# A change to a kernel

A Trainium2 kernel in raw Bass. Each change is traced through the code before it is run; then its result is given, and at the end why.

## The inputs

From the reference program:

~~~python
kernel_name = 'mk_adaln_attn_ffn_d1_seqx_r4_9fc849'
~~~

The reference program's inputs, by name, type and shape:

~~~text
x: float32 [8, 512, 256]
itok_B_0_7: int32 [8]
L0_cond_weight: float32 [8, 256, 256]
L0_cond_bias: float32 [8, 256]
L0_attn_W_Q: float32 [256, 256]
L0_attn_W_K: float32 [256, 256]
L0_attn_W_V: float32 [256, 256]
L0_attn_W_o: float32 [256, 256]
L0_cond2_wi: float32 [1024, 256]
L0_cond2_wo: float32 [256, 1024]
L0_cond2_common_wi_a: float32 [16, 256]
L0_cond2_common_wi_b: float32 [1024, 16]
L0_cond2_common_wo_a: float32 [16, 1024]
L0_cond2_common_wo_b: float32 [256, 16]
L0_cond2_experts_wi_a: float32 [8, 16, 256]
L0_cond2_experts_wi_b: float32 [8, 1024, 16]
L0_cond2_experts_wo_a: float32 [8, 16, 1024]
L0_cond2_experts_wo_b: float32 [8, 256, 16]
L0_ffn_w1: float32 [8, 256, 512]
L0_ffn_b1: float32 [8, 512]
L0_ffn_w2: float32 [8, 512, 512]
L0_ffn_b2: float32 [8, 512]
L0_ffn_w3: float32 [8, 512, 256]
L0_ffn_b3: float32 [8, 256]
L0_ffn_gate_w: float32 [256, 8]
L0_ffn_gate_b: float32 [8]
~~~

## The kernel

This version passes the check below. Parts that the changes do not touch are left out, as marked.

~~~python
from contextlib import ExitStack
import concourse.bass as bass
from concourse import mybir
F32 = mybir.dt.float32
F32R = mybir.dt.float32r
BF16 = mybir.dt.bfloat16
I32 = mybir.dt.int32
U32 = mybir.dt.uint32
ALU = mybir.AluOpType
ACT = mybir.ActivationFunctionType
AX = mybir.AxisListType
P = 128
B, S, D = 8, 512, 256
KD = D // P
TB = S // P
HEADS, DH = 16, 16
STRIP = 64
HC = HEADS * STRIP // P
PART = 32
F = 1024
KF = F // P
R = 16
RANK = 2 * R
COPIES = 4
LORA_LOADS, LORA_HIGHS, LORA_LOWS = 4, 6, 4
BASE_PIECES = 8
NE = 8
H = 512
KH = H // P
NT = B * TB
ROW = D + NE
AHEAD = 4
HIT_GROUP = NT // 4
TILES = (2 * B * S + NE * (P - 1)) // P
assert TILES % 2
TW = TILES + TILES % 2
ROUTE_REST = 3900
BIG = 1.0e30
W1_AT, W2_AT, W3_AT = 0, KD * H, KD * H + KH * H
W_ALL = W3_AT + KH * D
W_PIECE = 512
W_PIECES = W_ALL // W_PIECE
W_OPENING = (0, 10)
W_STEPS = (2, 8, 14, 19, 23, 28)
W_SLOTS = 3
RUN_AT = 2 * NT + NE
PV_BANK = 6
UNITS = TB * HEADS
PAIR = 2
T_LAG, PV_LAG = 1, 2
INV_LAG, RT_LAG, NORM_LAG = 1, 2, 3
STEPS = UNITS // PAIR + NORM_LAG
def units_at(step):
    def units(n):
        return range(PAIR * n, PAIR * n + PAIR) if 0 <= PAIR * n < UNITS else ()
    def tile(n):
        per = HEADS // PAIR
        return n // per if 0 <= n < UNITS // PAIR and n % per == per - 1 else None
    def quad(n):
        return range(PAIR * (n - 1), PAIR * (n + 1)) if n % 2 and 0 < PAIR * n < UNITS else ()
    return (units(step), units(step - T_LAG), quad(step - PV_LAG),
            tile(step - INV_LAG), tile(step - RT_LAG), tile(step - NORM_LAG))
PT_SLOTS = 6
BEHIND = PT_SLOTS - 4 + KD
def place_of(h):
    k, a, c = h // 8, h // 4 % 2, h % 4
    return 8 * k + 2 * c + a
HID_EARLY = 4
H_PIECES = 4
FILLERS = ([(("hid", j), k) for j in range(HID_EARLY, KF) for k in range(KD)] +
           [(("x1", t2), 0) for t2 in range(TB // 2)] + [(("low_o", 0), 0)] +
           [(("h", t), piece) for t in range(TB) for piece in range(H_PIECES)] +
           [(("next", o), k) for o in range(KD) for k in range(KD)] +
           [(("ht", k), 0) for k in range(KD)] + [(("gate", 0), 0), (("softmax", 0), 0)])
def filler_at(step, feeds, leads):
    name, piece = FILLERS[step]
    if name is None or not (leads if name[0] == "next" else feeds):
        return None, 0
    return name, piece
def opening(attends, feeds):
    quads = [[(w, 4 * c + pair) for pair in range(4)] for c in range(KD) for w in ("qs", "ks")]
    order = [] if feeds else [("cond", o) for o in range(KD)]
    order += [("q", 0), ("k", 0), ("x1t", 0), ("x1t", 1), ("q", 1), ("k", 1), ("v", 0)]
    order += quads[0] + [("low_i", 0)] + quads[1] + [("hid", 0), ("v", 1)] + quads[2] + [("hid", 1)] + quads[3]
    order += [("hid", j) for j in range(2, HID_EARLY)]
    ours = ("cond", "q", "k", "v", "qs", "ks")
    return [n for n in order if (attends if n[0] in ours else feeds)]
# ... lines 88 to 95 left out
    def take(name, kind):
        bank = rings[kind][turn[kind] % len(rings[kind])]
        turn[kind] += 1
        plan[name] = (bank, uses[bank])
        uses[bank] += 1
    for name in opening(attends, feeds):
        take(name, "linear")
    for step in range(STEPS):
# ... lines 104 to 123 left out
    def __init__(self, b):
        first, end, last = (isinstance(b, int) and b == i for i in (0, B - 1, B))
        self.n = b
        self.b = None if last else b
        self.p = None if first else b - 1
        self.leads = not end and not last
        self.plan = (Round.first_plan if first else Round.end_plan if end else Round.last_plan if last
                     else Round.full_plan)
        self.opening = opening(not last, not first)
    def filler(self, step):
        return filler_at(step, self.p is not None, self.leads)
    def start(self, i, more=0):
        if isinstance(self.n, int) and self.n == 0:
            return more
        if isinstance(self.n, int) and self.n == B:
            return Round.total(i) - Round.last_uses[i] + more
        return self.n * Round.full_uses[i] + (Round.first_uses[i] - Round.full_uses[i] + more)
    @staticmethod
    def total(i):
        return Round.first_uses[i] + (B - 2) * Round.full_uses[i] + Round.end_uses[i] + Round.last_uses[i]
def build_kernel(nc, xT, x_cond_w, x_cond_b, itok, wq, wk, wv, wo, wi_t, wo_t, lora_at, lora_wb, lora_ao, lora_bo,
                 gate_w, gate_b, w_all, b1, b2, b3, ident, maskd, tri, sel, iota_r, iota_t,
                 tok, thr, out):
    hrows = nc.dram_tensor("hrows", [B * S, ROW], F32, kind="Internal").ap()
    wsplit = nc.dram_tensor("wsplit", [NE, P, 2, W_ALL], F32, kind="Internal").ap()
# ... lines 149 to 151 left out
    with outer:
        def sb(name, shape, dt, ctx=outer):
            return ctx.enter_context(nc.sbuf_tensor(name, shape, dt))
        def sem(name):
            return outer.enter_context(nc.semaphore(name))
        bank = [outer.enter_context(nc.psum_tensor(f"bank{i}", [P, 512], F32)) for i in range(8)]
# ... lines 158 to 210 left out
        at_raw = sb("at_raw", [P, KD, RANK], F32, part_a)
        at_cat = sb("at_cat", [P, KD, COPIES, RANK], F32R, part_a)
        with ExitStack() as shared:
            wb_raw = sb("wb_raw", [COPIES * RANK, F], F32, shared)
        wb = sb("wb", [COPIES * RANK, F], F32R, part_a)
        ao_raw = sb("ao_raw", [P, KF, RANK], F32, part_a)
        ao_cat = sb("ao_cat", [P, KF, COPIES, RANK], F32R, part_a)
        with ExitStack() as shared:
            bo_raw = sb("bo_raw", [COPIES * RANK, D], F32, shared)
        bo = sb("bo", [COPIES * RANK, D], F32R, part_a)
        with ExitStack() as shared:
            wb_top = sb("wb_top", [COPIES * RANK, F], F32R, shared)
# ... lines 223 to 233 left out
            bo_top = sb("bo_top", [COPIES * RANK, D], F32R, shared)
# ... lines 235 to 318 left out
        free = [sem(f"bank{i}_drained") for i in range(8)]
# ... lines 320 to 328 left out
        s_lora_high = sem("s_lora_high")
# ... lines 330 to 334 left out
        s_lora = sem("s_lora")
        s_x1out = sem("s_x1out")
# ... lines 337 to 381 left out
        N_CONST, N_MID, N_RC = 5, 5, 5
        BX, BT1, BT2, BL1, BL2, BL3 = 0, 1, 2, 3, 4, 5
        block = outer.enter_context(nc.Block())
        def filled(eng, name, rd):
            i, k = rd.plan[name]
            eng.wait_ge(full[i], rd.start(i, k + 1))
        def drained(eng, name, rd):
            i, k = rd.plan[name]
            eng.wait_ge(free[i], rd.start(i, k + 2))
        def vacant(eng, name, rd, after=()):
            least = {rd.plan[name][0]: rd.plan[name][1] + 1}
            for other in after:
                i, k = rd.plan[other]
                least[i] = max(least.get(i, 0), k + 2)
            for i, v in least.items():
                eng.wait_ge(free[i], rd.start(i, v))
        def at(name, rd):
            return bank[rd.plan[name][0]]
        def done(ins, name, rd):
            ins.then_inc(full[rd.plan[name][0]], 1)
        def taken(ins, name, rd):
            ins.then_inc(free[rd.plan[name][0]], 1)
        def base_piece(n):
            if n < BASE_PIECES // 2:
                cols = slice(n % 2 * 512, (n % 2 + 1) * 512)
                return wi_high[:, n // 2, cols], wi_low[:, n // 2, cols], wi_raw[:, n // 2, cols]
            rows = slice(2 * (n - BASE_PIECES // 2), 2 * (n - BASE_PIECES // 2) + 2)
            return tuple(w[:, rows, :].rearrange("p j d -> p (j d)") for w in (wf_high, wf_low, wf_raw))
        def on_act(t):
            return t % 4 == 3 or (t % 2 == 1 and t >= 2 * HEADS)
        before_b = [Round.total(i) for i in range(8)]
        PRE_BANK, ID_BANK = 0, 1
        LEAD_BANKS = (3, 7)
# ... lines 415 to 417 left out
        def _(sp):
# ... lines 419 to 421 left out
            def expert_of(b):
                return sp.value_load(itok_sb[0:1, bass.ds(b, 1)], min_val=0, max_val=NE - 1)
            def load_in(b, e):
                sp.dma_start(x_in[:, :, :], xT[bass.ds(b, 1), :, :, :].rearrange("o p k t -> (o p) k t")
                             ).then_inc(s_in, 16)
                sp.dma_start(wc_sb[:, :, :], x_cond_w[bass.ds(e, 1), :, :, :].rearrange("o p k t -> (o p) k t")
                             ).then_inc(s_in, 16)
                sp.dma_start(bc_sb[:, :], x_cond_b[bass.ds(e, 1), :, :].rearrange("o p k -> (o p) k")
                             ).then_inc(s_in, 16)
            def load_lora(e):
                sp.dma_start(at_raw[:, :, :], lora_at[bass.ds(e, 1), :, :, :].rearrange("o p k r -> (o p) k r")
                             ).then_inc(s_lora, 16)
                sp.dma_start(wb_raw[:, :], lora_wb[bass.ds(e, 1), :, :].rearrange("o r n -> (o r) n")
                             ).then_inc(s_lora, 16)
                sp.dma_start(ao_raw[:, :, :], lora_ao[bass.ds(e, 1), :, :, :].rearrange("o p k r -> (o p) k r")
                             ).then_inc(s_lora, 16)
                sp.dma_start(bo_raw[:, :], lora_bo[bass.ds(e, 1), :, :].rearrange("o r n -> (o r) n")
                             ).then_inc(s_lora, 16)
            def load_res(b):
                sp.dma_start(x_res[:, :, :], xT[bass.ds(b, 1), :, :, :].rearrange("o p k t -> (o p) k t")
                             ).then_inc(s_xres, 16)
            def value(rd, name, more):
                i, k = rd.plan[name]
                v = rd.start(i, k + more)
                return v if isinstance(v, int) else sp.snap(v)
            def wait_for(rd, sems, names, values):
                for name, v in zip(names, values):
                    sp.wait_ge(sems[rd.plan[name][0]], v)
                    sp.sem_inc(s_tick, 1)
# ... lines 451 to 453 left out
            x1s = [("x1", t2) for t2 in range(TB // 2)]
            def turn(rd, last=False):
                if rd.b is not None:
                    if not last:
                        b1_ = rd.b + 1 if isinstance(rd.b, int) else sp.snap(rd.b + 1)
                        e_next = expert_of(b1_)
                        if rd.p is None:
                            v_read = value(rd, conds[-1], 1)
                            v_cond = [value(rd, n, 2) for n in conds]
                        else:
                            v_led = [(i, sp.snap(rd.start(i)), sp.snap(rd.start(i, 1))) for i in LEAD_BANKS]
                    if rd.p is not None:
                        e = expert_of(rd.b)
                if rd.p is not None:
                    p = rd.p if isinstance(rd.p, int) else sp.snap(rd.p)
                    v_hdone = rd.p + 1 if isinstance(rd.p, int) else rd.b
                    v_x1t = [value(rd, n, 2) for n in x1ts]
                    v_h = [value(rd, n, 1) for n in hs]
                    v_x1 = [value(rd, n, 2) for n in x1s]
                if rd.b is not None and not last:
                    if rd.p is None:
                        wait_for(rd, full, conds[-1:], [v_read])
                        wait_for(rd, free, conds, v_cond)
                    else:
                        for i, v_full, v_free in v_led:
                            sp.wait_ge(full[i], v_full)
                            sp.sem_inc(s_tick, 1)
                            sp.wait_ge(free[i], v_free)
                            sp.sem_inc(s_tick, 1)
                    load_in(b1_, e_next)
                if rd.p is not None:
                    if rd.b is not None:
                        wait_for(rd, free, x1ts, v_x1t)
                        load_res(rd.b)
                    wait_for(rd, free, x1s, v_x1)
                    sp.dma_start(out[bass.ds(p, 1), :, :].rearrange("o (t p) d -> p (o t) d", p=P),
                                 x1_sb[:, :, :]).then_inc(s_x1out, 16)
                    if rd.b is not None:
                        wait_for(rd, full, hs, v_h)
                        load_lora(e)
                    sp.wait_ge(s_hdone, v_hdone)
                    sp.sem_inc(s_tick, 1)
                    sp.dma_start(hrows[bass.ds(p * S, S), :].rearrange("(t p) d -> p t d", p=P),
                                 h_sb[:, :, :]).then_inc(s_hout, 16)
# ... lines 498 to 515 left out
            turn(Round(B))
            sp.wait_ge(s_x1out, 16 * B + 1)
            sp.wait_ge(s_hout, 16 * B + 1)
            for i in range(8):
                sp.wait_ge(full[i], before_b[i])
                sp.wait_ge(free[i], before_b[i] + 1)
            sp.dma_start(tri_f[:, :], tri).then_inc(s_rconst, 16)
            sp.dma_start(iota_r_sb[:, :], iota_r).then_inc(s_rconst, 16)
# ... lines 524 to 547 left out
        def _(pe):
            for i in range(8):
                pe.sem_inc(free[i], 1)
            def mm(*a, **k):
                return nc.tensor.matmul(*a, **k)
            def product(rd, n, piece=None):
# ... lines 554 to 556 left out
                b, p = rd.b, rd.p
                def dst():
                    return at(n, rd)
                if what in ("cond", "next"):
                    if piece in (None, 0):
                        if m == 0:
                            pe.wait_ge(s_in, b * 48 + (48 if what == "cond" else 96))
                        vacant(pe, n, rd)
                    for k in range(KD) if piece is None else (piece,):
                        ins = mm(dst()[:, :], wc_sb[:, k, m * P:(m + 1) * P], x_in[:, k, :],
                                 start=(k == 0), stop=(k == KD - 1))
                    if piece not in (None, KD - 1):
                        return
                elif what in ("q", "k"):
                    if n == ("q", 0) and p is not None:
                        for i in LEAD_BANKS:
                            pe.wait_ge(free[i], rd.start(i, 1))
                    vacant(pe, n, rd, [("cond", o) for o in range(KD)] if n == ("q", 0) and p is None else ())
                    if p is None and m == 0:
                        pe.wait_ge(s_prep, 1 if what == "q" else 2)
                    w_high, w_low = (wq_high, wq_low) if what == "q" else (wk_high, wk_low)
                    for k in range(KD):
                        for w, x in ((w_high, cond_high), (w_high, cond_low), (w_low, cond_high)):
                            ins = mm(dst()[:, :], w[:, k, m * P:(m + 1) * P], x[:, k, :],
                                     start=(k == 0 and w is w_high and x is cond_high), stop=(k == KD - 1 and w is w_low))
                elif what == "v":
                    vacant(pe, n, rd)
                    if p is None and m == 0:
                        pe.wait_ge(s_prep, 3)
# ... lines 586 to 623 left out
                elif what == "x1t":
                    if m == 0:
                        pe.wait_ge(free[PV_BANK], rd.start(PV_BANK, 1))
                    vacant(pe, n, rd)
                    for k in range(KD):
# ... lines 629 to 750 left out
            pe.wait_ge(s_rconst, 16 * N_RC)
            pe.wait_ge(free[PRE_BANK], before_b[PRE_BANK] + 1)
            mm(bank[PRE_BANK][:, 0:NT * NE], tri_sb[:, :], hots[:, :, :].rearrange("p t e -> p (t e)"),
               start=True, stop=False, skip_group_check=True)
# ... lines 755 to 759 left out
            ins.then_inc(full[PRE_BANK], 1)
            pe.wait_ge(free[ID_BANK], before_b[ID_BANK] + 1)
            for n in range(2 * NT // HIT_GROUP):
                pe.wait_ge(s_hit_r, n + 1)
# ... lines 764 to 771 left out
            def places(j):
                pe.load(s_regs, slots[0:1, bass.ds(j, 1), :].rearrange("p o d -> p (o d)"))
                return [pe.snap(reg, min_val=0, max_val=W_SLOTS - 1) for reg in s_regs[:3]]
            def place_of_tile(j):
                return pe.value_load(slots[0:1, j, 0:1], min_val=0, max_val=W_SLOTS - 1)
            def loads_until(j):
                return pe.value_load(nwait[0:1, bass.ds(j, 1)], min_val=16, max_val=16 * NE)
            def up(i, j):
                return before_c[i] + 1 + j
            def x_trans(j, buffer):
                pe.wait_ge(s_xg, 16 * j + 16)
                pe.wait_ge(free[BX], up(BX, j))
                for k in range(KD):
                    ins = nc.tensor.transpose(bank[BX][:, k * P:(k + 1) * P],
                                              xg[:, buffer, k * P:(k + 1) * P], id_f[:, :])
                ins.then_inc(full[BX], 1)
            def g_trans(j, g, s_g, bt):
                pe.wait_ge(s_g, j + 1)
                pe.wait_ge(free[bt], up(bt, j))
                for k in range(KH):
                    ins = nc.tensor.transpose(bank[bt][:, k * P:(k + 1) * P], g[:, k * P:(k + 1) * P], id_f[:, :])
                ins.then_inc(full[bt], 1)
            def dense(dst, high, low, where, first, width, ks):
                for k in range(ks):
                    cols = slice(first + k * width, first + (k + 1) * width)
                    w_h, w_l = (wst[:, bass.ds(where, 1), part, cols].rearrange("p o n -> p (o n)") for part in (0, 1))
                    mm(dst, high[:, k, :], w_h, start=(k == 0), stop=False)
                    mm(dst, high[:, k, :], w_l, start=False, stop=False)
                    ins = mm(dst, low[:, k, :], w_h, start=False, stop=(k == ks - 1))
                return ins
            def layer1(j, where, v_w):
                pe.wait_ge(s_w, v_w)
                pe.sem_inc(s_tick, 1)
                pe.wait_ge(free[BX], up(BX, j) + 1)
                dense(bank[BL1][:, :], xgt_high, xgt_low, where, W1_AT, H, KD).then_inc(full[BL1], 1)
            def layer2(j, where):
                pe.wait_ge(free[BT1], up(BT1, j) + 1)
                dense(bank[BL2][:, :], g1t_high, g1t_low, where, W2_AT, H, KH).then_inc(full[BL2], 1)
            def layer3(j, where):
                pe.wait_ge(free[BT2], up(BT2, j) + 1)
                pe.wait_ge(free[BL3], up(BL3, j))
                dense(bank[BL3][:, 0:D], g2t_high, g2t_low, where, W3_AT, D, KH).then_inc(full[BL3], 1)
            def step(p, has, buffer):
# ... lines 815 to 831 left out
            def some(j):
                return 0 <= j < TILES
# ... lines 834 to 844 left out
        def _(act):
            act.sem_inc(s_x1out, 1)
            def cast(b, n):
                act.wait_ge(s_wpiece, b * (16 * W_PIECES) + 16 * (n + 1))
                nc.scalar.copy(w_high[:, :], w_rest[:, :]).then_inc(s_whigh, 1)
            def take(rd, n, piece=None):
                what, m = n
                b, p = rd.b, rd.p
                if what == "cond" or what == "next" and piece == KD - 1:
                    if m == 0:
                        act.wait_ge(s_in, b * 48 + (48 if what == "cond" else 96))
                    filled(act, n, rd)
                    nc.scalar.activation(cond_high[:, m, :], at(n, rd)[:, :], ACT.Identity, bias=bc_sb[:, m:m + 1]
                                         ).then_inc(s_cond_high, 1)
                    return
                elif what in ("q", "k"):
                    filled(act, n, rd)
                    nc.scalar.copy(parts[:, m, 0 if what == "q" else 2, :], at(n, rd)[:, :]).then_inc(s_hi, 1)
                    return
                elif what == "v":
                    filled(act, n, rd)
                    v_ps = at(n, rd)[:, :].rearrange("p (q a c d) -> p q a c d", a=2, c=4, d=DH)
                    v_to = v_sb[:, 2 * m:2 * m + 2, :, :, :].rearrange("p t (k a c) s d -> p (t k) a c s d", a=2, c=4)
                    for half in range(2):
                        ins = nc.scalar.copy(v_to[:, :, half, :, half, :], v_ps[:, :, half, :, :])
                elif what in ("qs", "ks") and m % 2 == 0:
                    filled(act, n, rd)
                    ins = nc.scalar.copy((q_sb if what == "qs" else k_sb)[:, m, :], at(n, rd)[:, :])
                elif what == "x1t":
                    drained(act, n, rd)
                    nc.scalar.copy(x_high[:, m, :], x1t[:, m, :]).then_inc(s_x_high, 1)
                    return
                elif what == "low_i":
                    filled(act, n, rd)
                    nc.scalar.activation(low_i[:, :], at(n, rd)[:, :], ACT.Identity, scale=2.0
                                         ).then_inc(s_low_high, 1)
                    return
                elif what == "low_o":
                    filled(act, n, rd)
                    nc.scalar.activation(low_o[:, :], at(n, rd)[:, :], ACT.Identity, scale=2.0).then_inc(s_low_high, 1)
                    return
                elif what == "hid" and piece in (None, KD - 1):
                    filled(act, n, rd)
                    nc.scalar.activation(hid_high[:, m, :], at(n, rd)[:, :], ACT.Relu).then_inc(s_hid_high, 1)
                    return
                elif what == "ht" and m == 1:
                    filled(act, n, rd)
                    ins = nc.scalar.copy(ht_sb[:, 1, :], at(n, rd)[:, :])
                elif what == "gate":
                    act.wait_ge(s_gneg, p + 1)
                    nc.scalar.activation(gexp[:, :, :], gexp[:, :, :], ACT.Exp).then_inc(s_gexp, 1)
                    return
                elif what == "x1":
                    if m == 0:
                        act.wait_ge(s_x1out, p * 16 + 1)
                    filled(act, n, rd)
                    ins = nc.scalar.copy(x1_sb[:, 2 * m:2 * m + 2, :].rearrange("p t d -> p (t d)"), at(n, rd)[:, :])
                else:
                    return
                taken(ins, n, rd)
            def lora_high(p):
                act.wait_ge(s_lora, 16 * LORA_LOADS * (p + 1))
                nc.scalar.copy(at_cat[:, :, :, :], at_raw[:, :, :].unsqueeze(2).to_broadcast([P, KD, COPIES, RANK])
                               ).then_inc(s_lora_high, 1)
                rest = slice(3 * RANK, COPIES * RANK)
                nc.scalar.copy(wb_top[rest, :], wb_raw[rest, :]).then_inc(s_lora_high, 1)
                nc.scalar.copy(wb[0:3 * RANK, :], wb_raw[0:3 * RANK, :]).then_inc(s_lora_high, 1)
                nc.scalar.copy(ao_cat[:, :, :, :], ao_raw[:, :, :].unsqueeze(2).to_broadcast([P, KF, COPIES, RANK])
                               ).then_inc(s_lora_high, 1)
                act.wait_ge(s_x1out, p * 16 + 1)
                nc.scalar.copy(bo_top[rest, :], bo_raw[rest, :]).then_inc(s_lora_high, 1)
                nc.scalar.copy(bo[0:3 * RANK, :], bo_raw[0:3 * RANK, :]).then_inc(s_lora_high, 1)
            def turn(rd):
                b, p = rd.b, rd.p
                if p is not None:
                    lora_high(p)
                for n in rd.opening:
                    if p is None and n == ("q", 0):
                        act.wait_ge(s_const, 16 * N_CONST)
                        nc.scalar.copy(id_b[:, :], id_f[:, :])
                        nc.scalar.copy(mask_b[:, :], mask_f[:, :]).then_inc(s_idb, 1)
                        act.wait_ge(s_vzero, 1)
                        nc.scalar.activation(wq_high[:, :, :], wq_raw[:, :, :], ACT.Identity, scale=DH ** -0.5
                                             ).then_inc(s_prep_high, 1)
                        nc.scalar.copy(wk_high[:, :, :], wk_raw[:, :, :]).then_inc(s_prep_high, 1)
                        nc.scalar.copy(wv_high[:, :, :], wv_raw[:, :, :]).then_inc(s_prep_high, 1)
                    if p is None and n == ("qs", 0):
                        act.wait_ge(s_sel_f, 16)
                        nc.scalar.copy(sel_sb[:, :, :], sel_f[:, :, :]).then_inc(s_sel, 1)
                    take(rd, n)
                    if b is not None and rd.opening.index(n) in W_OPENING:
                        cast(b, W_OPENING.index(rd.opening.index(n)))
                for step in range(STEPS):
                    n_fill, piece = rd.filler(step)
                    if b is None:
                        if n_fill is not None:
                            take(rd, n_fill, piece)
                        continue
                    ss, ts, _, _, rt, _ = units_at(step)
                    for s in ss:
                        i, h = divmod(s, HEADS)
                        n = ("s", s)
                        act.wait_ge(s_max, b * UNITS + (s + 1))
                        if h == 0 and i >= 2:
                            act.wait_ge(s_rrep, b * TB + (i - 1))
                        taken(nc.scalar.activation(probs[:, s % 4, 0:(i + 1) * P], at(n, rd)[:, 0:(i + 1) * P], ACT.Exp,
                                                   bias=nmax[:, s % 8:s % 8 + 1], accum_out=rsum[:, i % 2, place_of(h):place_of(h) + 1]),
                              n, rd)
                    for t in ts:
                        if on_act(t):
                            n = ("t", t)
                            w = (t // HEADS + 1) * P
                            filled(act, n, rd)
                            taken(nc.scalar.copy(probs_t[:, t % PT_SLOTS, 0:w], at(n, rd)[:, 0:w]), n, rd)
                    if step in W_STEPS:
                        cast(b, len(W_OPENING) + W_STEPS.index(step))
                    if p is None and step < BASE_PIECES:
                        if step == 0:
                            act.wait_ge(s_mid, 16 * N_MID)
                        high, _, raw = base_piece(step)
                        nc.scalar.copy(high, raw).then_inc(s_base_high, 1)
                    if rt is not None:
                        n = ("rt", rt)
                        filled(act, n, rd)
                        if rt > 0:
                            drained(act, ("pv", rt - 1), rd)
                        taken(nc.scalar.copy(rt_sb[:, :], at(n, rd)[:, 0:D]), n, rd)
                    if n_fill is not None:
                        take(rd, n_fill, piece)
            turn(Round(0))
            for b in range(1, B - 1):
                turn(Round(b))
            turn(Round(B - 1))
            turn(Round(B))
            def gelu(j, z, g, s_z, s_g):
                act.wait_ge(s_z, j + 1)
                nc.scalar.activation(g[:, :], z[:, :], ACT.Gelu).then_inc(s_g, 1)
            def fl(i, j):
                return before_b[i] + (1 if i == PRE_BANK else 0) + 1 + j
            def high(j, i, dst, n, s_high):
                act.wait_ge(full[i], fl(i, j))
                nc.scalar.copy(dst[:, :, :].rearrange("p k t -> p (k t)"), bank[i][:, 0:n]).then_inc(s_high, 1)
            def step(p, has):
                if has(p):
                    gelu(p, z1, g1, s_z1, s_g1)
                if has(p + 1):
                    high(p + 1, BX, xgt_high, D, s_xh)
                if has(p - 1):
                    gelu(p - 1, z2, g2, s_z2, s_g2)
                if has(p):
                    high(p, BT1, g1t_high, H, s_g1h)
                if has(p - 1):
                    high(p - 1, BT2, g2t_high, H, s_g2h)
            def some(j):
                return 0 <= j < TILES
# ... lines 1000 to 1004 left out
                step(p, some)
        @block.vector
        def _(dve):
            V = nc.vector
            dve.sem_inc(s_hout, 1)
            def low_part(rd, n):
                what, m = n
                p = rd.p
                if what == "x1t":
                    dve.wait_ge(s_x_high, p * KD + (m + 1))
                    V.tensor_tensor(x_low[:, m, :], x1t[:, m, :], x_high[:, m, :].bitcast(F32), ALU.subtract
                                    ).then_inc(s_x_low, 1)
            def lora_low(p):
                rest = slice(3 * RANK, COPIES * RANK)
                parts_of = ((at_cat[:, :, 2, :], at_raw[:, :, :], at_cat[:, :, 0, :]),
                            (wb[rest, :], wb_raw[rest, :], wb_top[rest, :]),
                            (ao_cat[:, :, 2, :], ao_raw[:, :, :], ao_cat[:, :, 0, :]),
                            (bo[rest, :], bo_raw[rest, :], bo_top[rest, :]))
                for highs, (low, raw, high) in zip((1, 3, 4, 6), parts_of):
                    dve.wait_ge(s_lora_high, p * LORA_HIGHS + highs)
                    V.tensor_tensor(low, raw, high.bitcast(F32), ALU.subtract).then_inc(s_lora_low, 1)
            def take(rd, n, piece=None):
                what, m = n
                b, p = rd.b, rd.p
                if what == "cond" or what == "next" and piece == KD - 1:
                    dve.wait_ge(s_cond_high, (b if what == "cond" else b + 1) * KD + (m + 1))
                    ins = V.scalar_tensor_tensor(cond_low[:, m, :], at(n, rd)[:, :], bc_sb[:, m:m + 1],
                                                 cond_high[:, m, :].bitcast(F32), ALU.add, ALU.subtract)
                elif what in ("q", "k"):
                    slot = 0 if what == "q" else 2
                    dve.wait_ge(s_hi, b * (2 * KD) + (2 * m + slot // 2 + 1))
# ... lines 1036 to 1056 left out
                elif what == "hid" and piece in (None, KD - 1):
                    dve.wait_ge(s_hid_high, p * KF + (m + 1))
                    ins = V.scalar_tensor_tensor(hid_low[:, m, :], at(n, rd)[:, :], 0.0,
                                                 hid_high[:, m, :].bitcast(F32), ALU.max, ALU.subtract)
# ... lines 1061 to 1079 left out
                elif what == "softmax":
                    dve.wait_ge(s_gexp, p + 1)
                    V.tensor_reduce(gsum[:, :], gexp[:, :, :], AX.X, ALU.add).then_inc(s_gchain, 1)
                    dve.wait_ge(s_gchain, p * 3 + 2)
                    V.reciprocal(ginv[:, :], gsum[:, :]).then_inc(s_gchain, 1)
                    dve.wait_ge(s_gchain, p * 3 + 3)
                    V.tensor_tensor(h_sb[:, :, D:ROW], gexp[:, :, :], ginv[:, :].unsqueeze(2).to_broadcast([P, TB, NE]),
                                    ALU.mult).then_inc(s_hdone, 1)
                    return
                else:
                    return
                taken(ins, n, rd)
            def turn(rd):
                b, p = rd.b, rd.p
                if p is not None:
                    lora_low(p)
                for before, n in zip([None] + rd.opening, rd.opening + [None]):
                    if p is None and n == ("q", 0):
                        for w, (low, raw, high) in enumerate(((wq_low, wq_raw, wq_high), (wk_low, wk_raw, wk_high),
                                                              (wv_low, wv_raw, wv_high))):
                            dve.wait_ge(s_prep_high, w + 1)
                            V.scalar_tensor_tensor(low[:, :, :], raw[:, :, :], DH ** -0.5 if w == 0 else 1.0,
                                                   high[:, :, :].bitcast(F32), ALU.mult, ALU.subtract).then_inc(s_prep, 1)
                    if n == ("low_i", 0):
                        low_part(rd, before)
                    if n is not None:
                        take(rd, n)
                    if before is not None and n != ("low_i", 0):
                        low_part(rd, before)
                for step in range(STEPS):
                    n_fill, piece = rd.filler(step - 1) if step > 0 else (None, 0)
                    if b is None:
                        if n_fill is not None:
                            take(rd, n_fill, piece)
                        continue
                    ss, ts, _, inv, _, norm = units_at(step)
                    for s in ss:
                        n = ("s", s)
                        filled(dve, n, rd)
                        V.tensor_reduce(nmax[:, s % 8:s % 8 + 1], at(n, rd)[:, 0:(s // HEADS + 1) * P], AX.X, ALU.max,
                                        negate=True).then_inc(s_max, 1)
                    if norm is not None:
                        n = ("pv", norm)
                        drained(dve, ("rt", norm), rd)
                        filled(dve, n, rd)
                        taken(V.tensor_tensor(ot_sb[:, :, norm * P:(norm + 1) * P],
                                              at(n, rd)[:, 0:D].rearrange("p (k t) -> p k t", k=KD),
                                              rt_sb[:, :].rearrange("p (k t) -> p k t", k=KD), ALU.mult), n, rd)
                    for t in ts:
                        if not on_act(t):
                            n = ("t", t)
                            w = (t // HEADS + 1) * P
                            filled(dve, n, rd)
                            taken(V.tensor_copy(probs_t[:, t % PT_SLOTS, 0:w], at(n, rd)[:, 0:w]), n, rd)
                    if n_fill is not None:
                        take(rd, n_fill, piece)
                    if p is None and 0 < step <= BASE_PIECES:
                        high, low, raw = base_piece(step - 1)
                        dve.wait_ge(s_base_high, step)
                        V.tensor_tensor(low, raw, high.bitcast(F32), ALU.subtract).then_inc(s_base_low, 1)
                    if inv is not None:
                        drained(dve, ("s", inv * HEADS + HEADS - 1), rd)
                        V.reciprocal(rinv[:, :], rsum[:, inv % 2, :]).then_inc(s_chain, 1)
                        dve.wait_ge(s_chain, b * TB + (inv + 1))
                        V.tensor_copy(rrep[:, :].rearrange("p (h d) -> p h d", d=DH),
                                      rinv[:, :].unsqueeze(2).to_broadcast([P, HEADS, DH])).then_inc(s_rrep, 1)
                if p is not None:
                    take(rd, *rd.filler(STEPS - 1))
            turn(Round(0))
            for b in range(1, B - 1):
                turn(Round(b))
# ... lines 1151 to 1153 left out
            def link(ins):
                links[0] += 1
                ins.then_inc(s_rchain, 1)
                dve.wait_ge(s_rchain, links[0])
            def over_e(ap):
                return ap.unsqueeze(2).to_broadcast([P, NT, NE])
            for i in range(8):
                dve.wait_ge(full[i], before_b[i])
                dve.wait_ge(free[i], before_b[i] + 1)
            dve.wait_ge(s_rconst, 16 * N_RC)
            link(V.memset(ones_b[:, :], 1.0))
# ... lines 1165 to 1190 left out
            V.scalar_tensor_tensor(pre[:, :, :], tbase[:, 0:NE].unsqueeze(1).to_broadcast([P, NT, NE]), float(P),
                                   bank[PRE_BANK][:, 0:NT * NE].rearrange("p (t e) -> p t e", e=NE),
                                   ALU.mult, ALU.add).then_inc(free[PRE_BANK], 1)
            dve.wait_ge(free[PRE_BANK], before_b[PRE_BANK] + 2)
            for c in range(2):
                link(V.tensor_tensor(rk[:, :, :], hot[c][:, :, :], pre[:, :, :], ALU.mult))
# ... lines 1197 to 1201 left out
            def by_tile(ap):
                return ap.unsqueeze(1).to_broadcast([1, TILES, NE])
            def by_row(ap):
                return ap.unsqueeze(1).to_broadcast([1, NE, NE])
            def by_col(ap):
                return ap.unsqueeze(2).to_broadcast([1, NE, NE])
# ... lines 1208 to 1247 left out
            dve.wait_ge(s_hitu, 2 * NT // HIT_GROUP)
            V.tensor_copy(ids_g[:, :], bank[ID_BANK][:, 0:TILES]).then_inc(free[ID_BANK], 1)
            dve.wait_ge(free[ID_BANK], before_b[ID_BANK] + 2)
            link(V.tensor_scalar(ids_f[:, :], ids_g[:, :], -1.0, 0.0, ALU.add, ALU.max))
            link(V.tensor_copy(gather_id[:, :], ids_f[:, :]))
# ... lines 1253 to 1258 left out
            def experts(j):
                dve.load(e_regs, etab[0:1, bass.ds(max(j, 0), 1) if isinstance(j, int) else bass.ds(j, 1), :]
                         .rearrange("p o d -> p (o d)"))
                e = [dve.snap(reg, min_val=0, max_val=NE - 1) for reg in e_regs]
                return [None] * -j + e if isinstance(j, int) and j < 0 else e
            def up(i, j):
                return before_c[i] + 1 + j
            def fl(i, j):
                return before_b[i] + (1 if i == PRE_BANK else 0) + 1 + j
            def low(j, i, dst, top, n, s_high):
                dve.wait_ge(s_high, j + 1)
                V.tensor_tensor(dst[:, :, :].rearrange("p k t -> p (k t)"), bank[i][:, 0:n],
                                top[:, :, :].rearrange("p k t -> p (k t)").bitcast(F32), ALU.subtract
                                ).then_inc(free[i], 1)
            def x_low_part(j, e, buffer):
                dve.wait_ge(s_xg, 16 * j + 16)
                V.tensor_copy(wsel[:, bass.ds(j, 1)],
                              xg[:, bass.ds(buffer, 1), bass.ds(e + D, 1)].rearrange("p o d -> p (o d)")).then_inc(s_wsel, 1)
                low(j, BX, xgt_low, xgt_high, D, s_xh)
            def add_bias(j, e, bl, z, bias, s_z):
                dve.wait_ge(full[bl], fl(bl, j))
                V.tensor_tensor(z[:, :], bank[bl][:, :], bias[:, bass.ds(e, 1), :].rearrange("p o n -> p (o n)"),
                                ALU.add).then_inc(s_z, 1)
            def step(p, has):
# ... lines 1283 to 1289 left out
                if has(p - 2):
                    dve.wait_ge(full[BL3], fl(BL3, p - 2))
                    V.tensor_tensor(y0[:, :], bank[BL3][:, 0:D], b3_sb[:, bass.ds(e[0], 1), :].rearrange("p o n -> p (o n)"),
                                    ALU.add).then_inc(free[BL3], 1)
                if has(p):
                    low(p, BT1, g1t_low, g1t_high, H, s_g1h)
                if has(p - 2):
                    dve.wait_ge(free[BL3], up(BL3, p - 2) + 1)
                    if not (isinstance(p, int) and p <= 3):
                        dve.wait_ge(s_add, 16 * (p - 3))
# ... lines 1300 to 1302 left out
            def some(j):
                return 0 <= j < TILES
# ... lines 1305 to 1313 left out
        def _(pool):
# ... lines 1315 to 1346 left out
            pool.wait_ge(s_hout, 16 * B + 1)
            pool.wait_ge(s_x1out, 16 * B + 1)
            def gather(j, vj1, buffer):
                nc.gpsimd.tensor_copy(gid[:, :], gather_id[:, bass.ds(j, 1)]).then_inc(s_gid, 1)
                pool.wait_ge(s_gid, vj1)
                pool.sem_inc(s_tick, 1)
                nc.gpsimd.indirect_dma_start(
                    xg[:, buffer, :], None, hrows,
                    bass.IndirectOffsetOnAxis(ap=gid[:, 0:1], axis=0),
                    bounds_check=B * S - 1, oob_is_err=False).then_inc(s_xg, 16)
            def scatter(j, vj1, buffer):
                nc.gpsimd.tensor_copy(sid[:, :], scatter_id[:, bass.ds(j, 1)]).then_inc(s_sid, 1)
                pool.wait_ge(s_sid, vj1)
                pool.wait_ge(s_y, vj1)
                pool.sem_inc(s_tick, 1)
                nc.gpsimd.indirect_dma_start(
                    out_rows, bass.IndirectOffsetOnAxis(ap=sid[:, 0:1], axis=0),
                    y_sb[:, buffer, :], None,
                    bounds_check=B * S - 1, oob_is_err=False, compute_op=ALU.add).then_inc(s_add, 16)
            def gid_free(v_row):
                pool.wait_ge(s_xg, v_row)
                pool.sem_inc(s_tick, 1)
            def xg_free(v_bank, v_sel):
                pool.wait_ge(full[BX], v_bank)
                pool.sem_inc(s_tick, 1)
                pool.wait_ge(s_wsel, v_sel)
                pool.sem_inc(s_tick, 1)
# ... lines 1374 to 1382 left out
            def turn(p, odd):
                v_added, v_done, v_wsel, v_next = (pool.snap(v) for v in (16 * (p - 2), p - 1, p + 2, p + 4))
                v_landed = pool.snap(16 * (p + 3))
                v_bx = pool.snap(p + (filled_x + 2))
                v_row, v_tile = pool.snap(p + 3), pool.snap(p - 2)
                xg_free(v_bx, v_wsel)
                gid_free(v_landed)
                gather(v_row, v_next, 1 - odd)
                pool.wait_ge(s_add, v_added)
                scatter(v_tile, v_done, odd)
# ... lines 1393 to 1403 left out
_OUTS = [((B, S, D), "float32")]
def kernel(**inputs):
# ... lines 1406 to 1409 left out
    def chunked(w):
        n, k, m = w.shape
        return w.reshape(n, k // P, P, m).transpose(0, 2, 1, 3)
    def get(name):
        return _np.asarray(inputs[name])
    def both(name):
        common, own = get("L0_cond2_common_" + name), get("L0_cond2_experts_" + name)
        return _np.stack([_np.concatenate([common, e], axis=common.shape.index(R)) for e in own])
    iota = _np.arange(P, dtype=_np.float32)
    data = {
# ... lines 1420 to 1430 left out
        "lora_wb": _np.tile(both("wi_b").transpose(0, 2, 1), (1, COPIES, 1)),
        "lora_ao": chunked(both("wo_a").transpose(0, 2, 1)),
        "lora_bo": _np.tile(both("wo_b").transpose(0, 2, 1), (1, COPIES, 1)),
# ... lines 1434 to 1442 left out
        "sel": _np.stack([_np.tile(_np.kron(_np.eye(2), _np.kron(rows, _np.eye(DH))), (4, 1))
                          for rows in ([[1, 0, 1, 0]], [[0, 1, 0, 1]], [[1, 1, 0, 0]], [[0, 0, 1, 1]])],
                         axis=1).astype(_np.float32),
        "iota_r": _np.tile(iota, (P, 1)),
        "iota_t": _np.tile(_np.arange(TW, dtype=_np.float32), (P, 1)),
        "tok": (_np.arange(NT)[None, :] * P + _np.arange(P)[:, None] + 1).astype(_np.float32),
        "thr": _np.tile(_np.concatenate([_np.arange(2 * NT) * P, NE - _np.arange(NE), _np.tri(NE).reshape(-1),
# ... lines 1450 to 1453 left out
    for name, a in data.items():
        a = _np.ascontiguousarray(a)
        arrays[f"in_{name}"] = a
        args.append(nc.dram_tensor(f"in_{name}", a.shape, _mybir.dt.from_np(a.dtype), kind="ExternalInput").ap())
    for i, (shape, dtype) in enumerate(_OUTS):
        dt = _mybir.dt.from_np(_np.dtype(dtype))
        args.append(nc.dram_tensor(f"out_{i}", shape, dt, kind="ExternalOutput").ap())
# ... lines 1461 to 1464 left out
~~~

## The check

Each version is built for the chip and then run in the instruction-level simulator with its race detector on. The run must end, and the outputs must be finite and agree with the reference within bounds. A version can fail by a data race, a semaphore race, a deadlock, NaN or inf, wrong values, a read of memory that it has not written, or a refusal by the build. The simulator fills memory that was never written with NaN and refuses most reads of bytes that still belong to an earlier tile. The race detector takes semaphore waits and drains, with what follows from them, as order. Queue order serves between TensorE's matmuls and transposes, except in the row-tile case below; on another engine it does not order a compute instruction's write after an earlier compute instruction's read, whatever the distance. It also counts as data races, when nothing orders them, two engines on one PSUM bank and 32-partition quadrant, reads included; two matmuls from different row tiles of one tiling mode into one bank and quadrant; and two Pool instructions in which different Q7 cores both read or both write the same 16 partitions, the cores being counted from each operand's start partition. A wait on an engine's compute instruction covers its earlier compute instructions. Most reads of SBUF or PSUM bytes last written under another tensor's name are refused, padding included.

## Change 1, to the kernel above

~~~diff
--- before.py
+++ after.py
@@ -70,8 +70,10 @@
 FILLERS = ([(("hid", j), k) for j in range(HID_EARLY, KF) for k in range(KD)] +
            [(("x1", t2), 0) for t2 in range(TB // 2)] + [(("low_o", 0), 0)] +
            [(("h", t), piece) for t in range(TB) for piece in range(H_PIECES)] +
-           [(("next", o), k) for o in range(KD) for k in range(KD)] +
-           [(("ht", k), 0) for k in range(KD)] + [(("gate", 0), 0), (("softmax", 0), 0)])
+           [(("next", 0), 0), (("ht", 0), 0), (("next", 0), 1), (("ht", 1), 0), (("next", 1), 0),
+            (("gate", 0), 0), (("next", 1), 1), (("softmax", 0), 0)])
+LORA_STEPS = {30: (0, 1), 31: (1, 2), 32: (2, 3), 33: (3, 4), 34: (4, 6)}
+LOW_STEPS = {31: (0, 1), 33: (1, 2), 34: (2, 4)}
 def filler_at(step, feeds, leads):
     name, piece = FILLERS[step]
     if name is None or not (leads if name[0] == "next" else feeds):
@@ -569,8 +571,8 @@
                         return
                 elif what in ("q", "k"):
                     if n == ("q", 0) and p is not None:
-                        for i in LEAD_BANKS:
-                            pe.wait_ge(free[i], rd.start(i, 1))
+                        for o in range(KD):
+                            drained(pe, ("next", o), Round(b - 1))
                     vacant(pe, n, rd, [("cond", o) for o in range(KD)] if n == ("q", 0) and p is None else ())
                     if p is None and m == 0:
                         pe.wait_ge(s_prep, 1 if what == "q" else 2)
@@ -902,22 +904,19 @@
                 else:
                     return
                 taken(ins, n, rd)
-            def lora_high(p):
-                act.wait_ge(s_lora, 16 * LORA_LOADS * (p + 1))
-                nc.scalar.copy(at_cat[:, :, :, :], at_raw[:, :, :].unsqueeze(2).to_broadcast([P, KD, COPIES, RANK])
-                               ).then_inc(s_lora_high, 1)
+            def lora_high(p, first, last):
                 rest = slice(3 * RANK, COPIES * RANK)
-                nc.scalar.copy(wb_top[rest, :], wb_raw[rest, :]).then_inc(s_lora_high, 1)
-                nc.scalar.copy(wb[0:3 * RANK, :], wb_raw[0:3 * RANK, :]).then_inc(s_lora_high, 1)
-                nc.scalar.copy(ao_cat[:, :, :, :], ao_raw[:, :, :].unsqueeze(2).to_broadcast([P, KF, COPIES, RANK])
-                               ).then_inc(s_lora_high, 1)
-                act.wait_ge(s_x1out, p * 16 + 1)
-                nc.scalar.copy(bo_top[rest, :], bo_raw[rest, :]).then_inc(s_lora_high, 1)
-                nc.scalar.copy(bo[0:3 * RANK, :], bo_raw[0:3 * RANK, :]).then_inc(s_lora_high, 1)
+                if first == 0:
+                    act.wait_ge(s_lora, 16 * LORA_LOADS * (p + 1))
+                if first == 4:
+                    act.wait_ge(s_x1out, p * 16 + 1)
+                for dst, src in ((at_cat[:, :, :, :], at_raw[:, :, :].unsqueeze(2).to_broadcast([P, KD, COPIES, RANK])),
+                                 (wb_top[rest, :], wb_raw[rest, :]), (wb[0:3 * RANK, :], wb_raw[0:3 * RANK, :]),
+                                 (ao_cat[:, :, :, :], ao_raw[:, :, :].unsqueeze(2).to_broadcast([P, KF, COPIES, RANK])),
+                                 (bo_top[rest, :], bo_raw[rest, :]), (bo[0:3 * RANK, :], bo_raw[0:3 * RANK, :]))[first:last]:
+                    nc.scalar.copy(dst, src).then_inc(s_lora_high, 1)
             def turn(rd):
                 b, p = rd.b, rd.p
-                if p is not None:
-                    lora_high(p)
                 for n in rd.opening:
                     if p is None and n == ("q", 0):
                         act.wait_ge(s_const, 16 * N_CONST)
@@ -958,6 +957,8 @@
                             taken(nc.scalar.copy(probs_t[:, t % PT_SLOTS, 0:w], at(n, rd)[:, 0:w]), n, rd)
                     if step in W_STEPS:
                         cast(b, len(W_OPENING) + W_STEPS.index(step))
+                    if step in LORA_STEPS:
+                        lora_high(b, *LORA_STEPS[step])
                     if p is None and step < BASE_PIECES:
                         if step == 0:
                             act.wait_ge(s_mid, 16 * N_MID)
@@ -1014,13 +1015,12 @@
                     dve.wait_ge(s_x_high, p * KD + (m + 1))
                     V.tensor_tensor(x_low[:, m, :], x1t[:, m, :], x_high[:, m, :].bitcast(F32), ALU.subtract
                                     ).then_inc(s_x_low, 1)
-            def lora_low(p):
+            def lora_low(p, first, last):
                 rest = slice(3 * RANK, COPIES * RANK)
-                parts_of = ((at_cat[:, :, 2, :], at_raw[:, :, :], at_cat[:, :, 0, :]),
-                            (wb[rest, :], wb_raw[rest, :], wb_top[rest, :]),
-                            (ao_cat[:, :, 2, :], ao_raw[:, :, :], ao_cat[:, :, 0, :]),
-                            (bo[rest, :], bo_raw[rest, :], bo_top[rest, :]))
-                for highs, (low, raw, high) in zip((1, 3, 4, 6), parts_of):
+                for highs, low, raw, high in ((1, at_cat[:, :, 2, :], at_raw[:, :, :], at_cat[:, :, 0, :]),
+                                              (3, wb[rest, :], wb_raw[rest, :], wb_top[rest, :]),
+                                              (4, ao_cat[:, :, 2, :], ao_raw[:, :, :], ao_cat[:, :, 0, :]),
+                                              (6, bo[rest, :], bo_raw[rest, :], bo_top[rest, :]))[first:last]:
                     dve.wait_ge(s_lora_high, p * LORA_HIGHS + highs)
                     V.tensor_tensor(low, raw, high.bitcast(F32), ALU.subtract).then_inc(s_lora_low, 1)
             def take(rd, n, piece=None):
@@ -1091,8 +1091,6 @@
                 taken(ins, n, rd)
             def turn(rd):
                 b, p = rd.b, rd.p
-                if p is not None:
-                    lora_low(p)
                 for before, n in zip([None] + rd.opening, rd.opening + [None]):
                     if p is None and n == ("q", 0):
                         for w, (low, raw, high) in enumerate(((wq_low, wq_raw, wq_high), (wk_low, wk_raw, wk_high),
@@ -1133,6 +1131,8 @@
                             taken(V.tensor_copy(probs_t[:, t % PT_SLOTS, 0:w], at(n, rd)[:, 0:w]), n, rd)
                     if n_fill is not None:
                         take(rd, n_fill, piece)
+                    if step in LOW_STEPS:
+                        lora_low(b, *LOW_STEPS[step])
                     if p is None and 0 < step <= BASE_PIECES:
                         high, low, raw = base_piece(step - 1)
                         dve.wait_ge(s_base_high, step)
~~~

### Trace

1. Hunks in order.
 - `FILLERS`: slots 27..34 become next0.0, ht0, next0.1, ht1, next1.0, gate, next1.1, softmax. This touches the filler banks and the order of takes on PE, ACT and DVE.
 - `LORA_STEPS` and `LOW_STEPS`: new step tables.
 - `product`, ("q", 0): the waits on `LEAD_BANKS` (3, 7) become `drained(pe, ("next", o), Round(b - 1))`.
 - `lora_high(p, first, last)`: the same six copies, sliced, called with b at steps 30..34 instead of with p at the opening.
 - `lora_low(p, first, last)`: the same four subtractions, called at steps 31, 33 and 34.
 Buffers: at_cat, wb, wb_top, ao_cat, bo, bo_top and the raws. Semaphores: s_lora, s_x1out, s_lora_high, s_lora_low.

2. Table length. hid takes 4*2 = 8 slots (0..7), x1 takes 8 and 9, low_o takes 10, h takes 16 (11..26), and the new list takes 8 (27..34). The sum is 35. STEPS = 64/2 + 3 = 35, so `FILLERS[step]` stays in range, and `rd.filler(STEPS - 1)` is still softmax.

3. Does each lora slice happen once? ACT slices (0,1), (1,2), (2,3), (3,4), (4,6) give six increments per round, equal to LORA_HIGHS. DVE slices (0,1), (1,2), (2,4) give four, equal to LORA_LOWS. `lora_high(b)` runs in rounds 0..7, because `if b is None: ... continue` skips round 8. The old calls ran with p = 0..7 in rounds 1..8. The totals and the numbering of both counters are equal.

4. Is the data for b there at step 30 of round b? `load_lora(e)` on SP uses `e = expert_of(rd.b)` in round b, after `wait_for(rd, full, hs, v_h)`. The last h piece is slot 26. ACT waits `16 * LORA_LOADS * (p + 1)` with p = b: 64 in round 0, 256 in round 3, 512 in round 7. SP issues the load for b = 7 in round 7 and needs nothing from steps 30 and later before it. The load for b = 0 is in SP lines that are left out; the printed SP turn of round 0 waits only on the cond banks. Nothing printed ties it to a later round.

5. Do the new writes meet PE reads of the previous factors? The readers are low_i and hid (slots up to 7), low_o (10) and h (up to 26). The load waited for h to be full, and TensorE matmuls complete in program order, so those reads are over. ACT waits on s_lora and inherits that. DVE waits on s_lora_high and inherits it too. The writes of at_cat, wb, ao_cat and bo close here.

6. ACT against DVE inside the split. DVE 31 needs highs b*6+1, given at ACT 30. DVE 33 needs +3, given at ACT 31 and 32. DVE 34 needs +4 and +6, given at ACT 33 and 34. At ACT 34 the wait is s_x1out >= b*16+1. In round 1 that is 17: the initial 1 plus the output of p = 0, issued in round 1 after slots 8 and 9 drain. In round 0 it is 1, from `act.sem_inc(s_x1out, 1)`. In round 7 it is 113, seven outputs. SP can issue each before ACT 34.

7. The in-place pairs wb_raw/wb and bo_raw/bo keep disjoint rows: ACT copies 0:96, and DVE writes 96:128 after the top copy. This remains from the old order. All start partitions are 0 or 96.

8. What lies under wb_top and bo_top? The allocation lines of what lies under them are left out. The s_x1out wait suits bo_top over an output buffer, and with p = b it covers output b-1, the last one written then. For wb_top no overlapping name is printed. A buffer live in steps 31..33, such as probs or ht_sb, would clash, but nothing printed places one there. The question stays open as a risk.

9. ("q", 0) on PE. `Round(b - 1)` for b = 1 gives Round(0) with first_plan, provided b is a Python int. `product` has plain waits with no tick, and ACT and DVE loop with `range`, so an int fits. `drained` waits k+2 on free, meaning this use has been drained. DVE signals it after cond_low, and before that it waited for s_cond_high, so both cond_high and cond_low are written. The bank of q0 itself is guarded by `vacant`. The removed wait on the gate's drain guards no operand of q.

10. SP still uses LEAD_BANKS for load_in. `rd.start(i)` counts every earlier use of banks 3 and 7, so the order inside them does not matter, but both nexts must lie in them. psum_plan is left out. If the filler ring is these two banks, takes next0, ht0, ht1, next1 land on A, B, A, B, so next0 and next1 still split over both. In round 0 only the two nexts are taken, again one each.

11. Could the tighter reuse deadlock? Under a two-bank ring ht1 at slot 30 reuses the bank of next0, which ends at slot 29. It needs DVE's take of filler(29) at DVE step 30, which follows `filled` for t = 58 there. If PE issued its step-30 filler before the transposes of that step, PE and DVE would block each other. If PE issues transposes first, DVE proceeds. `step` on PE and the ring are left out, so this is a possible fault and not shown. The other reuses are two or more steps apart: ht0 at 28 against h ending at 26, next1 at 31 against ht0 at 28, gate at 32 against ht1 at 30.

12. The gate handshake. ACT step 32 waits s_gneg >= p+1, given by DVE in its step 33 take. Before it, DVE 32 needs t = 62 from PE and `drained(("s", 63))` from ACT 31. DVE 33 has no s, t or norm, and its lora_low comes after the take. ACT 32 ran its t = 63 and lora slice before blocking. The handshake ends. ACT's softmax wait on DVE is absent, and DVE's gexp wait comes after its loop.

13. cond_high and cond_low are rewritten at slots 29 and 33. Readers q, k, v were in the opening, and `filled` on a later PE product orders them. x_in and wc_sb stay until both nexts are full, through step 10's waits.

14. Weighing. The printed waits close the factor loads, the split, the counters and the q0 dependency. Among the things that rest on unseen lines are PE's order around slot 30, the filler ring and what wb_top overlays. The riskiest new access is the ACT write of wb, wb_top and ao_cat while round b is still running. It is closed by `act.wait_ge(s_lora, 16 * LORA_LOADS * (p + 1))` behind SP's wait on the h banks. The forecast is a pass, with deadlock and a race on wb_top as the remaining risks.

Verdict before the run: it passes the check (chance of passing: 66 in 100).

### Result

The version passed the check. It also gave the right result on a Trainium2 chip.

## Why change 1 passed

A near version deadlocked:

~~~text
DeadlockException: Deadlock detected!
simulate(): machine quiescent with 22 timeline(s) still parked — deadlock:
  core 0 I-11389: parked on SemWait { wait: SyncWait { sync_type: semaphore, id: 132, ant_name: Some("s_x1out"), wait_mode: sem_ge_imm, wait_value: Some(33), wait_reg: None }, receive_overhead_ns: 8 }
  core 0 I-13777: parked on SemWait { wait: SyncWait { sync_type: semaphore, id: 125, ant_name: Some("s_lora_high"), wait_mode: sem_ge_imm, wait_value: Some(12), wait_reg: None }, receive_overhead_ns: 7 }
[cut]
~~~

From that version to this one:

~~~diff
--- before.py
+++ after.py
@@ -910,5 +910,5 @@
                     act.wait_ge(s_lora, 16 * LORA_LOADS * (p + 1))
                 if first == 4:
-                    act.wait_ge(s_x1out, (p + 1) * 16 + 1 if p else 1)
+                    act.wait_ge(s_x1out, p * 16 + 1)
                 for dst, src in ((at_cat[:, :, :, :], at_raw[:, :, :].unsqueeze(2).to_broadcast([P, KD, COPIES, RANK])),
                                  (wb_top[rest, :], wb_raw[rest, :]), (wb[0:3 * RANK, :], wb_raw[0:3 * RANK, :]),
~~~

The easiest place to break was the output wait in `lora_high`, now called with `b` at steps 30 to 34 of round b. `s_x1out` starts at 1 (`act.sem_inc(s_x1out, 1)`) and gains 16 per output. In round b, SP issues the output of `p` = b - 1, after the `x1` banks of slots 8 and 9 drain. So round 1 can reach 17, and `act.wait_ge(s_x1out, p * 16 + 1)` with p = 1 asks for exactly 17; round 7 asks for 113, seven outputs.

The near version asked for `(p + 1) * 16 + 1 if p else 1`. In round 1 that is 33, the value in its message. The second 16 comes only from the output of 1, issued in round 2, after ACT has drained round 2's `x1` products. ACT was still parked in round 1. The DVE timeline parked on `s_lora_high` at 12 fits `p * LORA_HIGHS + 6` with p = 1: the `bo` subtraction at step 34, whose two ACT copies stand behind the parked wait. The message gives semaphores and values, not code lines, so that tie is by number.

The rule comes from the code: a wait may ask only for increments whose issue does not depend on passing it. The smaller value still covers output b - 1, the last issued by then.

The trace in hindsight. Step 6 decided it: it counted 17 in round 1 and 113 in round 7 and found that SP can issue each output before ACT step 34. That is the line where the near version fails. 

Step 8 (what `wb_top` and `bo_top` lie over), step 10 (which banks the filler ring uses) and step 11 (PE's order around slot 30) rested on left-out lines or an assumed two-bank ring; step 9's remark on the gate's drain likewise. The pass settles that neither step 11's deadlock nor step 8's race occurs in the simulator, though not which unseen line prevents them. The correct result on the chip is reported separately.

To carry over. When a block moves from the next round's opening into the current round, recount each wait in it against the increments that other engines can issue before that point, for the first rounds and the last, and check that the awaited increment does not need the waiting engine to go on.
